# A change to a kernel

A Trainium2 kernel in Tile for eight cores. Each change is traced through the code before it is run; then its result is given, and at the end why.

## The inputs

From the reference program:

~~~python
kernel_name = 'mk_xattn_ffn_d2_seqx_r8_54e696'
~~~

The reference program's inputs, by name, type and shape, before any split over the cores:

~~~text
x: bfloat16 [32, 128, 128]
ctx_1024: bfloat16 [32, 128, 128]
L0_xattn_w_q: bfloat16 [128, 128]
L0_xattn_b_q: bfloat16 [128]
L0_xattn_w_k: bfloat16 [128, 128]
L0_xattn_b_k: bfloat16 [128]
L0_xattn_w_v: bfloat16 [128, 128]
L0_xattn_b_v: bfloat16 [128]
L0_xattn_w_o: bfloat16 [128, 128]
L0_xattn_b_o: bfloat16 [128]
L0_ffn_gate_w: bfloat16 [8, 128]
L0_ffn_expert_w: bfloat16 [8, 128, 128]
L1_xattn_Wq: bfloat16 [128, 128]
L1_xattn_bq: bfloat16 [128]
L1_xattn_Wk: bfloat16 [128, 128]
L1_xattn_bk: bfloat16 [128]
L1_xattn_Wv: bfloat16 [128, 128]
L1_xattn_bv: bfloat16 [128]
L1_xattn_Wo: bfloat16 [128, 128]
L1_xattn_bo: bfloat16 [128]
L1_ffn_router_w: bfloat16 [128, 8]
L1_ffn_gate_proj: bfloat16 [8, 128, 352]
L1_ffn_up_proj: bfloat16 [8, 128, 352]
L1_ffn_down_proj: bfloat16 [8, 352, 128]
~~~

## The kernel

This version passes the check below.

~~~python
import heapq
import numpy as np
import concourse.bass as bass
import concourse.tile as tile
from concourse import mybir
BF = mybir.dt.bfloat16
FH = mybir.dt.float16
F32 = mybir.dt.float32
U32 = mybir.dt.uint32
ACTF = mybir.ActivationFunctionType
ALU = mybir.AluOpType
PSUM = bass.MemoryType.PSUM
NB = 4
P = 128
H = 16
DH = 8
E = 8
F = 352
SCALE = float(1.0 / np.sqrt(8.0))
def input_shard_spec():
    ax = ("core_a", "core_b", "hbm")
    return {"x": (ax, None, None), "ctx_1024": (ax, None, None)}
def kernel(tc, ins, outs):
    nc = tc.nc
    out = outs[0]
    x_d, ctx_d = ins["x"], ins["ctx_1024"]
    hm = ((np.arange(P)[:, None] // DH) % 4 == np.arange(4)[None, :]).astype(np.float32)
    cst_d = nc.inline_tensor(np.concatenate([hm, np.tile(np.arange(8, dtype=np.float32), (P, 1))], axis=1), "c_f32")
    with (
        tc.tile_pool(name="const", bufs=1) as cp,
        tc.tile_pool(name="work", bufs=4) as wp,
        tc.tile_pool(name="ps", bufs=8, space=PSUM) as ps,
    ):
        def gen(shape, dt=F32):
            return ps.tile(shape, dt, name="g", tag="g")
        def wk(shape, dt, name, bufs=None):
            if bufs is None:
                return wp.tile(shape, dt, name=name, tag=name)
            return wp.tile(shape, dt, name=name, tag=name, bufs=bufs)
        cx = cp.tile([P, NB, P], BF, name="cx")
        nc.scalar.dma_start(out=cx[:], in_=ctx_d.rearrange("b t d -> t b d"))
        xb = cp.tile([P, NB, P], BF, name="xb")
        nc.sync.dma_start(out=xb[:], in_=x_d.rearrange("b t d -> t b d"))
        w0 = cp.tile([P, 4, P], BF, name="w0")
        names0 = ["L0_xattn_w_q", "L0_xattn_w_k", "L0_xattn_w_v", "L0_xattn_w_o"]
        nc.scalar.dma_start(out=w0[:, 1, :], in_=ins[names0[1]][:, :])
        cst = cp.tile([P, 12], F32, name="cst")
        nc.sync.dma_start(out=cst[:], in_=cst_d[:])
        hmask = cst[:, 0:4]
        iota8 = cst[:, 4:12]
        nc.sync.dma_start(out=w0[:, 0, :], in_=ins[names0[0]][:, :])
        nc.sync.dma_start(out=w0[:, 2, :], in_=ins[names0[2]][:, :])
        nc.sync.dma_start(out=w0[:, 3, :], in_=ins[names0[3]][:, :])
        bo = cp.tile([P, 2, P], BF, name="bo")
        nc.sync.dma_start(out=bo[:, 0, :], in_=ins["L0_xattn_b_o"][:].partition_broadcast(P))
        gw = cp.tile([E, P], BF, name="gw")
        nc.sync.dma_start(out=gw[:], in_=ins["L0_ffn_gate_w"][:, :])
        ew = cp.tile([P, E, P], BF, name="ew")
        nc.sync.dma_start(out=ew[:], in_=ins["L0_ffn_expert_w"].rearrange("e f h -> f e h"))
        w1 = cp.tile([P, 4, P], BF, name="w1")
        for i, n in enumerate(["L1_xattn_Wq", "L1_xattn_Wk", "L1_xattn_Wv", "L1_xattn_Wo"]):
            nc.sync.dma_start(out=w1[:, i, :], in_=ins[n][:, :])
        nc.sync.dma_start(out=bo[:, 1, :], in_=ins["L1_xattn_bo"][:].partition_broadcast(P))
        rw = cp.tile([P, E], BF, name="rw")
        nc.sync.dma_start(out=rw[:], in_=ins["L1_ffn_router_w"][:, :])
        wg = cp.tile([P, E * F + 32], BF, name="wg")
        wu = cp.tile([P, E * F + 32], BF, name="wu")
        nc.sync.dma_start(out=wg[:, :E * F].rearrange("d (e f) -> d e f", e=E),
                          in_=ins["L1_ffn_gate_proj"].rearrange("e d f -> d e f"))
        nc.sync.dma_start(out=wu[:, :E * F].rearrange("d (e f) -> d e f", e=E),
                          in_=ins["L1_ffn_up_proj"].rearrange("e d f -> d e f"))
        wd = cp.tile([P, E, 3, P], BF, name="wd")
        dn = ins["L1_ffn_down_proj"]
        nc.sync.dma_start(out=wd[:, :, 0, :], in_=dn[:, 0:128, :].rearrange("e f d -> f e d"))
        nc.sync.dma_start(out=wd[:, :, 1, :], in_=dn[:, 128:256, :].rearrange("e f d -> f e d"))
        nc.sync.dma_start(out=wd[:96, :, 2, :], in_=dn[:, 256:352, :].rearrange("e f d -> f e d"))
        if True:
            zero = cp.tile([P, 512], BF, name="zero")
            idb = cp.tile([P, P], BF, name="idb")
            idh = cp.tile([P, P], FH, name="idh")
            mhalf = cp.tile([P, NB], F32, name="mhalf")
            pb = cp.tile([P, 4], BF, name="pb")
            pbf = cp.tile([P, 4], F32, name="pbf")
            nc.vector.memset(zero[:], 0.0)
            nc.vector.memset(idb[:], 1.0)
            nc.vector.memset(mhalf[:], -0.5)
            nc.gpsimd.affine_select(out=idb[:], in_=idb[:], pattern=[[-1, P]], compare_op=ALU.is_equal, fill=0.0,
                                    base=0, channel_multiplier=1)
            for i, n in enumerate(["L0_xattn_b_q", "L0_xattn_b_v", "L1_xattn_bq", "L1_xattn_bv"]):
                nc.gpsimd.dma_start(out=pb[:, i:i + 1], in_=ins[n][:].unsqueeze(1))
            nc.vector.tensor_copy(idh[:], idb[:])
            warm = gen([P, 512])
            for _ in range(7):
                nc.tensor.matmul(warm[:], lhsT=zero[:, 0:P], rhs=zero[:], start=True, stop=True)
            cxT = cp.tile([P, NB, P], BF, name="cxT")
            w0T = cp.tile([P, 4, P], BF, name="w0T")
            W = [[w0T[:, i, :] for i in range(4)], [w1[:, i, :] for i in range(4)]]
            xn0 = cp.tile([P, NB, P], FH, name="xn0")
            xnT = cp.tile([P, NB, P], FH, name="xnT")
            mv0 = cp.tile([P, NB, 2], F32, name="mv0")
            rs0 = cp.tile([P, NB], F32, name="rs0")
            KT, V = [None] * 2, [None] * 2
            KT[0] = cp.tile([P, 4, NB * P], FH, name="ktm0")
            KT[1] = cp.tile([P, 4, NB * P], FH, name="ktm1")
            V[0] = cp.tile([P, NB, H, DH + 1], FH, name="v0")
            V[1] = cp.tile([P, NB, H, DH + 1], FH, name="v1")
            def stats0(b):
                st = wk([P, 6], F32, "st")
                nc.vector.bn_stats(out=st[:], in_=xb[:, b, :])
                nc.vector.bn_aggr(out=mv0[:, b, :], in_=st[:])
            def rstd0(b0, b1):
                nc.vector.tensor_scalar(rs0[:, b0:b1], mv0[:, b0:b1, 1], 1e-5, None, ALU.add)
                nc.gpsimd.tensor_tensor(rs0[:, b0:b1], rs0[:, b0:b1], mhalf[:, b0:b1], ALU.pow)
            def norm0(b):
                nc.vector.tensor_scalar(xn0[:, b, :], xb[:, b, :], mv0[:, b, 0:1], rs0[:, b:b + 1], ALU.subtract, ALU.mult)
            def transposed(src_aps, ident, dt):
                tp = gen([P, len(src_aps), P], dt)
                for i, s in enumerate(src_aps):
                    nc.tensor.transpose(tp[:, i, :], s, ident)
                return tp
            stats0(0)
            rstd0(0, 1)
            t_cx = transposed([cx[:, b, :] for b in range(NB)], idb[:], BF)
            nc.scalar.copy(cxT[:], t_cx[:])
            t_wk = transposed([w0[:, 1, :]], idb[:], BF)
            nc.vector.tensor_copy(w0T[:, 1:2, :], t_wk[:])
            t_wq = transposed([w0[:, 0, :]], idb[:], BF)
            nc.vector.tensor_copy(w0T[:, 0:1, :], t_wq[:])
            g_k = gen([P, NB * P])
            nc.tensor.matmul(g_k[:], lhsT=W[0][1], rhs=cxT[:].rearrange("p b t -> p (b t)"), start=True, stop=True)
            norm0(0)
            t_x0 = transposed([xn0[:, 0, :]], idh[:], FH)
            for j in range(2):
                nc.scalar.mul(KT[0][:, j, :], g_k[:], hmask[:, j:j + 1])
            for j in range(2, 4):
                nc.vector.tensor_scalar(KT[0][:, j, :], g_k[:], hmask[:, j:j + 1], None, ALU.mult)
                if j == 2:
                    nc.vector.tensor_copy(xnT[:, 0:1, :], t_x0[:])
            nc.gpsimd.tensor_copy(pbf[:, 0:2], pb[:, 0:2])
            for b in range(1, NB):
                stats0(b)
            rstd0(1, 4)
            t_wv = transposed([w0[:, 2, :]], idb[:], BF)
            nc.scalar.copy(w0T[:, 2:3, :], t_wv[:])
            t_wo = transposed([w0[:, 3, :]], idb[:], BF)
            def setup1():
                yield "P", 0.1
                nc.gpsimd.memset(V[0][:, :, :, DH:DH + 1], 1.0)
                g = gen([P, NB, H, DH])
                for b in range(NB):
                    nc.tensor.matmul(g[:, b, :, :].rearrange("p h d -> p (h d)"), lhsT=cxT[:, b, :], rhs=W[0][2],
                                     start=True, stop=True)
                for b in range(1, NB):
                    norm0(b)
                yield "V", 0.7
                t_x = transposed([xn0[:, b, :] for b in range(1, NB)], idh[:], FH)
                yield "P", 0.3
                nc.vector.tensor_copy(xnT[:, 1:NB, :], t_x[:])
                yield "V", 0.3
                nc.vector.tensor_copy(V[0][:, :, :, 0:DH], g[:])
                yield "V", 0.6
                nc.scalar.copy(w0T[:, 3:4, :], t_wo[:])
                yield "A", 0.2
            ewT = cp.tile([P, E, P], BF, name="ewT")
            gwT = cp.tile([P, E], BF, name="gwT")
            cmask = cp.tile([P, P], BF, name="cmask")
            def setup2():
                yield None, 2.0
                tp = gen([P, E], BF)
                nc.tensor.transpose(tp[:], gw[:], idb[:E, :E])
                nc.vector.tensor_copy(gwT[:], tp[:])
                nc.gpsimd.memset(cmask[:], 0.0)
                nc.gpsimd.affine_select(out=cmask[:], in_=cmask[:], pattern=[[1, P]], compare_op=ALU.is_ge, fill=-30000.0,
                                        base=0, channel_multiplier=-1)
                nc.gpsimd.tensor_copy(pbf[:, 2:4], pb[:, 2:4])
                nc.gpsimd.memset(wg[:, E * F:], 0.0)
                nc.gpsimd.memset(wu[:, E * F:], 0.0)
                yield "G", 1.0
                for k in range(2):
                    tp = gen([P, 4, P], BF)
                    for i in range(4):
                        nc.tensor.transpose(tp[:, i, :], ew[:, 4 * k + i, :], idb[:])
                    yield "P", 0.45
                    nc.vector.tensor_copy(ewT[:, 4 * k:4 * k + 4, :], tp[:])
                    yield "V", 0.33
                kt = cp.tile([P, NB * P], FH, name="kt1")
                g = gen([P, NB * P])
                nc.tensor.matmul(g[:], lhsT=W[1][1], rhs=cxT[:].rearrange("p b t -> p (b t)"), start=True, stop=True)
                yield "P", 0.43
                nc.scalar.copy(kt[:], g[:])
                yield "A", 0.48
                for j in range(4):
                    nc.vector.tensor_scalar(KT[1][:, j, :], kt[:], hmask[:, j:j + 1], None, ALU.mult)
                    yield "V", 0.26
                nc.gpsimd.memset(V[1][:, :, :, DH:DH + 1], 1.0)
                g = gen([P, NB, H, DH])
                for b in range(NB):
                    nc.tensor.matmul(g[:, b, :, :].rearrange("p h d -> p (h d)"), lhsT=cxT[:, b, :], rhs=W[1][2],
                                     start=True, stop=True)
                yield "P", 0.43
                nc.scalar.copy(V[1][:, :, :, 0:DH], g[:])
                yield "A", 0.48
            def layernorm(src, dst):
                st = wk([P, 6], F32, "st")
                nc.vector.bn_stats(out=st[:], in_=src)
                mv = wk([P, 2], F32, "mv")
                yield "V", 0.2
                nc.vector.bn_aggr(out=mv[:], in_=st[:])
                yield "V", 0.08
                rs = wk([P, 1], F32, "rs")
                nc.gpsimd.tensor_scalar(rs[:], mv[:, 1:2], 1e-5, None, ALU.add)
                nc.gpsimd.tensor_tensor(rs[:], rs[:], mhalf[:, 0:1], ALU.pow)
                yield "G", 0.78
                nc.vector.tensor_scalar(dst, src, mv[:, 0:1], rs[:], ALU.subtract, ALU.mult)
                yield "V", 0.3
            def attention(l, b, xT):
                q = gen([P, P])
                nc.tensor.matmul(q[:], lhsT=W[l][0], rhs=xT, start=True, stop=True)
                yield "P", 0.11
                qT = wk([P, P], FH, "qT")
                nc.vector.tensor_scalar(qT[:], q[:], pbf[:, 2 * l:2 * l + 1], None, ALU.add)
                yield "V", 0.26
                pr = wk([P, H, P], BF, "pr")
                for hf in range(2):
                    ss = []
                    for k in range(2):
                        s = gen([P, 4, P])
                        if l == 1:
                            nc.tensor.matmul(s[:], lhsT=idb[:], rhs=cmask[:].unsqueeze(1).broadcast_to([P, 4, P]),
                                             start=True, stop=False, skip_group_check=True)
                        ss.append(s)
                    for j in range(4):
                        for k in range(2):
                            r = slice(64 * hf + 32 * k, 64 * hf + 32 * k + 32)
                            nc.tensor.matmul(ss[k][:, j, :], lhsT=KT[l][r, j, b * P:(b + 1) * P], rhs=qT[r, :],
                                             start=(l == 0), stop=True, skip_group_check=True)
                    yield "P", 0.6 + 0.6 * l
                    for k in range(2):
                        g4 = 2 * hf + k
                        nc.scalar.activation(pr[:, 4 * g4:4 * g4 + 4, :], ss[k][:], ACTF.Exp, scale=SCALE)
                        yield "A", 0.48
                o = gen([P, H, DH + 1])
                for h in range(H):
                    nc.tensor.matmul(o[:, h, :], lhsT=pr[:, h, :], rhs=V[l][:, b, h, :], start=True, stop=True)
                yield "P", 0.43
                rc = wk([P, H], F32, "rc")
                nc.vector.reciprocal(rc[:], o[:, :, DH])
                on = wk([P, H, DH], FH, "on")
                nc.vector.tensor_tensor(on[:], o[:, :, 0:DH], rc[:].unsqueeze(2).broadcast_to([P, H, DH]), ALU.mult)
                yield "V", 0.5
                tp = gen([P, P], FH)
                nc.tensor.transpose(tp[:], on[:].rearrange("p h d -> p (h d)"), idh[:])
                yield "P", 0.11
                oT = wk([P, P], FH, "oT")
                nc.vector.tensor_scalar(oT[:], tp[:], pbf[:, 2 * l + 1:2 * l + 2], None, ALU.add)
                yield "V", 0.2
                y = gen([P, P])
                nc.tensor.matmul(y[:], lhsT=idb[:], rhs=bo[:, l, :], start=True, stop=False)
                if l == 0:
                    nc.tensor.matmul(y[:], lhsT=idb[:], rhs=xb[:, b, :], start=False, stop=False)
                nc.tensor.matmul(y[:], lhsT=oT[:], rhs=W[l][3], start=False, stop=True)
                yield "P", 0.33
                return y
            def transpose1(src, dst):
                tp = gen([P, P], FH)
                nc.tensor.transpose(tp[:], src, idh[:])
                yield "P", 0.11
                nc.scalar.copy(dst, tp[:])
                yield "A", 0.16
            def spread(w8, xn, dst):
                dg = wk([P, E, P], FH, "dg")
                for k in range(2):
                    nc.gpsimd.affine_select(out=dg[:, 4 * k:4 * k + 4, :], in_=w8[:, 4 * k:4 * k + 4].unsqueeze(2).broadcast_to([P, 4, P]),
                                            pattern=[[0, 4], [-1, P]], compare_op=ALU.is_equal, fill=0.0, base=0, channel_multiplier=1)
                yield "G", 1.16
                for k in range(2):
                    g = gen([P, 4, P])
                    nc.tensor.matmul(g[:].rearrange("p e t -> p (e t)"), lhsT=xn,
                                     rhs=dg[:, 4 * k:4 * k + 4, :].rearrange("p e t -> p (e t)"), start=True, stop=True)
                    yield "P", 0.43
                    if k == 0:
                        nc.scalar.copy(dst[:, 4 * k:4 * k + 4, :], g[:])
                        yield "A", 0.48
                    else:
                        nc.vector.tensor_copy(dst[:, 4 * k:4 * k + 4, :], g[:])
                        yield "V", 0.6
            x3 = cp.tile([P, NB, P], F32, name="x3")
            x3nT = cp.tile([P, NB, P], FH, name="x3nT")
            xw = [cp.tile([P, E, 2, P], FH, name="xw%d" % i) for i in range(2)]
            fin = cp.tile([P, NB, P], BF, name="fin")
            state = {"exp": 0, "router": 0}
            def batch(b):
                y = yield from attention(0, b, xnT[:, b, :])
                x1 = wk([P, P], F32, "x1")
                nc.scalar.copy(x1[:], y[:])
                xn = wk([P, P], FH, "xn")
                yield from layernorm(y[:], xn[:])
                xT = wk([P, P], FH, "xT")
                yield from transpose1(xn[:], xT[:])
                gs = gen([P, E])
                nc.tensor.matmul(gs[:], lhsT=xT[:], rhs=gwT[:], start=True, stop=True)
                yield "P", 0.05
                m8 = wk([P, 8], F32, "m8")
                nc.vector.max(out=m8[:], in_=gs[:])
                yield "V", 0.1
                i8 = wk([P, 8], U32, "i8")
                nc.vector.max_index(out=i8[:], in_max=m8[:], in_values=gs[:])
                yield "V", 0.1
                oh = wk([P, E], FH, "oh")
                nc.vector.tensor_tensor(oh[:], iota8, i8[:, 0:1].broadcast_to([P, E]), ALU.is_equal)
                yield "V", 0.1
                xe = wk([P, E, P], FH, "xe")
                yield from spread(oh[:], xn[:], xe)
                y = gen([P, P])
                nc.tensor.matmul(y[:], lhsT=xT[:], rhs=idh[:], start=True, stop=False)
                for e in range(E):
                    nc.tensor.matmul(y[:], lhsT=xe[:, e, :], rhs=ewT[:, e, :], start=False, stop=(e == E - 1))
                yield "P", 0.9
                x2 = wk([P, P], F32, "x2")
                nc.vector.tensor_tensor(x2[:], y[:], x1[:], ALU.add)
                yield "V", 0.2
                xn = wk([P, P], FH, "xn")
                yield from layernorm(x2[:], xn[:])
                xT = wk([P, P], FH, "xT")
                yield from transpose1(xn[:], xT[:])
                y = yield from attention(1, b, xT[:])
                nc.vector.tensor_tensor(x3[:, b, :], y[:], x2[:], ALU.add)
                yield "V", 0.2
                state["exp"] += 1
                xn = wk([P, P], FH, "xn")
                yield from layernorm(x3[:, b, :], xn[:])
                yield from transpose1(xn[:], x3nT[:, b, :])
                rs = gen([P, E])
                nc.tensor.matmul(rs[:], lhsT=x3nT[:, b, :], rhs=rw[:], start=True, stop=True)
                yield "P", 0.05
                m8 = wk([P, 8], F32, "m8")
                nc.vector.max(out=m8[:], in_=rs[:])
                yield "V", 0.1
                df = wk([P, 2], F32, "df")
                nc.vector.tensor_tensor(df[:, 0:1], m8[:, 0:1], m8[:, 1:2], ALU.subtract)
                nc.scalar.activation(df[:, 1:2], df[:, 0:1], ACTF.Tanh, scale=0.5)
                i8 = wk([P, 8], U32, "i8")
                nc.vector.max_index(out=i8[:], in_max=m8[:], in_values=rs[:])
                yield "V", 0.15
                oh2 = wk([P, 2, E], F32, "oh2")
                nc.vector.tensor_tensor(oh2[:], iota8.unsqueeze(1).broadcast_to([P, 2, E]),
                                        i8[:, 0:2].unsqueeze(2).broadcast_to([P, 2, E]), ALU.is_equal)
                hd = wk([P, 2, E], F32, "hd")
                yield "V", 0.1
                nc.vector.tensor_tensor(hd[:, 0, :], oh2[:, 0, :], oh2[:, 1, :], ALU.subtract)
                nc.vector.tensor_tensor(hd[:, 1, :], oh2[:, 0, :], oh2[:, 1, :], ALU.add)
                yield "V", 0.2
                w8f = wk([P, E], F32, "w8f")
                nc.vector.scalar_tensor_tensor(w8f[:], hd[:, 0, :], df[:, 1:2], hd[:, 1, :], ALU.mult, ALU.add)
                yield "V", 0.1
                w8 = wk([P, E], FH, "w8")
                nc.vector.tensor_scalar(w8[:], w8f[:], 0.5, None, ALU.mult)
                yield "V", 0.1
                yield from spread(w8[:], xn[:], xw[b // 2][:, :, b % 2, :])
                state["router"] += 1
            def moe(hf):
                while state["exp"] < NB or state["router"] < 2 * hf + 2:
                    yield None, 0.3
                xT = x3nT[:, 2 * hf:2 * hf + 2, :].rearrange("p b t -> p (b t)")
                pend = None
                y = None
                def down(u, hh):
                    for k in range(2):
                        e, i = divmod(2 * u + k, 3)
                        kk = 96 if i == 2 else 128
                        for t in range(2):
                            nc.tensor.matmul(y[:, t, :], lhsT=hh[:kk, k, 128 * t:128 * t + 128], rhs=wd[:kk, e, i, :],
                                             start=(u == 0 and k == 0 and t == 0), stop=(u == 11 and k == 1), skip_group_check=True)
                for u in range(12):
                    gp = gen([P, 2, 256])
                    for k in range(2):
                        e, i = divmod(2 * u + k, 3)
                        c = e * F + 128 * i
                        nc.tensor.matmul(gp[:, k, :], lhsT=wg[:, c:c + 128], rhs=xT, start=True, stop=True)
                    sg = wk([P, 2, 256], FH, "sg", 3)
                    nc.scalar.activation(sg[:], gp[:], ACTF.Silu)
                    up = gen([P, 2, 256])
                    for k in range(2):
                        e, i = divmod(2 * u + k, 3)
                        c = e * F + 128 * i
                        nc.tensor.matmul(up[:, k, :], lhsT=wu[:, c:c + 128],
                                         rhs=xw[hf][:, e, :, :].rearrange("p b t -> p (b t)"), start=True, stop=True)
                    yield "P", 0.55
                    hh = wk([P, 2, 256], FH, "hh", 4)
                    nc.vector.tensor_tensor(hh[:], up[:], sg[:], ALU.mult)
                    if pend is not None:
                        if y is None:
                            y = gen([P, 2, P])
                        down(*pend)
                        yield "P", 0.3
                    pend = (u, hh)
                down(*pend)
                nc.vector.tensor_tensor(fin[:, 2 * hf:2 * hf + 2, :], y[:], x3[:, 2 * hf:2 * hf + 2, :], ALU.add)
            free = {"P": 0.0, "A": 0.0, "V": 0.0, "G": 0.0, None: 0.0}
            heap = [(0.0, 8, setup1()), (0.0, 9, setup2())] + [(2.4 * b, b, batch(b)) for b in range(NB)] + [(1.0, 10, moe(0)), (1.0, 11, moe(1))]
            heapq.heapify(heap)
            while heap:
                t, k, gen_ = heapq.heappop(heap)
                try:
                    e, dt = next(gen_)
                except StopIteration:
                    continue
                if e == "P":
                    dt *= 0.6
                done = (t if e is None else max(t, free[e])) + dt
                free[e] = done
                heapq.heappush(heap, (done + 0.17, k, gen_))
        every = cp.tile([P, 8, NB * P], BF, name="every")
        with tc.collective(replica_groups=[list(range(8))], shared_outs=[every[:]], sems=1) as cc:
            (recv,) = cc.sems
            cc.remote_dma_broadcast_einops(every[:], fin[:].rearrange("p b d -> p (b d)"), remote_sem=recv, repeat="R p f -> S p R f")
            cc.wait_inc(recv, 16, acquire=[every[:]])
        nc.sync.dma_start(out=out.rearrange("(r b) t d -> t r b d", r=8),
                          in_=every[:].rearrange("p r (b d) -> p r b d", b=NB))
~~~

## The check

Each version is built for the chip and then run in the instruction-level simulator with its race detector on. The run must end, and the outputs must be finite and agree with the reference within bounds. A version can fail by a data race, a semaphore race, a deadlock, NaN or inf, wrong values, a read of memory that it has not written, or a refusal by the build. The simulator fills memory that was never written with NaN and refuses most reads of bytes that still belong to an earlier tile. Tile gives a tile its slot at its first write; tiles of one tag take their slots in the order in which the code first writes them, while other ready work may be reordered; a deadlock over slots is found when the kernel is built.

## Change 1, to the kernel above

~~~diff
--- before.py
+++ after.py
@@ -143,23 +143,30 @@
             t_wv = transposed([w0[:, 2, :]], idb[:], BF)
             nc.scalar.copy(w0T[:, 2:3, :], t_wv[:])
             t_wo = transposed([w0[:, 3, :]], idb[:], BF)
+            state = {"exp": 0, "router": 0}
+            def need(*keys):
+                while not all(state.get(k) for k in keys):
+                    yield None, 0.05
             def setup1():
-                yield "P", 0.1
                 nc.gpsimd.memset(V[0][:, :, :, DH:DH + 1], 1.0)
                 g = gen([P, NB, H, DH])
                 for b in range(NB):
                     nc.tensor.matmul(g[:, b, :, :].rearrange("p h d -> p (h d)"), lhsT=cxT[:, b, :], rhs=W[0][2],
                                      start=True, stop=True)
+                yield "P", 0.4
+                nc.vector.tensor_copy(V[0][:, :, :, 0:DH], g[:])
+                state["v0"] = 1
+                yield "V", 0.6
                 for b in range(1, NB):
                     norm0(b)
-                yield "V", 0.7
+                    yield "V", 0.22, "run"
                 t_x = transposed([xn0[:, b, :] for b in range(1, NB)], idh[:], FH)
-                yield "P", 0.3
+                yield "P", 0.2
                 nc.vector.tensor_copy(xnT[:, 1:NB, :], t_x[:])
+                state["xnT"] = 1
                 yield "V", 0.3
-                nc.vector.tensor_copy(V[0][:, :, :, 0:DH], g[:])
-                yield "V", 0.6
                 nc.scalar.copy(w0T[:, 3:4, :], t_wo[:])
+                state["wo"] = 1
                 yield "A", 0.2
             ewT = cp.tile([P, E, P], BF, name="ewT")
             gwT = cp.tile([P, E], BF, name="gwT")
@@ -169,6 +176,7 @@
                 tp = gen([P, E], BF)
                 nc.tensor.transpose(tp[:], gw[:], idb[:E, :E])
                 nc.vector.tensor_copy(gwT[:], tp[:])
+                state["gw"] = 1
                 nc.gpsimd.memset(cmask[:], 0.0)
                 nc.gpsimd.affine_select(out=cmask[:], in_=cmask[:], pattern=[[1, P]], compare_op=ALU.is_ge, fill=-30000.0,
                                         base=0, channel_multiplier=-1)
@@ -182,6 +190,7 @@
                         nc.tensor.transpose(tp[:, i, :], ew[:, 4 * k + i, :], idb[:])
                     yield "P", 0.45
                     nc.vector.tensor_copy(ewT[:, 4 * k:4 * k + 4, :], tp[:])
+                    state["ew%d" % k] = 1
                     yield "V", 0.33
                 kt = cp.tile([P, NB * P], FH, name="kt1")
                 g = gen([P, NB * P])
@@ -199,6 +208,7 @@
                                      start=True, stop=True)
                 yield "P", 0.43
                 nc.scalar.copy(V[1][:, :, :, 0:DH], g[:])
+                state["kv1"] = 1
                 yield "A", 0.48
             def layernorm(src, dst):
                 st = wk([P, 6], F32, "st")
@@ -216,13 +226,17 @@
             def attention(l, b, xT):
                 q = gen([P, P])
                 nc.tensor.matmul(q[:], lhsT=W[l][0], rhs=xT, start=True, stop=True)
-                yield "P", 0.11
+                yield "P", 0.06
                 qT = wk([P, P], FH, "qT")
-                nc.vector.tensor_scalar(qT[:], q[:], pbf[:, 2 * l:2 * l + 1], None, ALU.add)
-                yield "V", 0.26
+                if l == 0:
+                    nc.vector.tensor_scalar(qT[:], q[:], pbf[:, 2 * l:2 * l + 1], None, ALU.add)
+                    yield "V", 0.26
+                else:
+                    nc.scalar.activation(qT[:], q[:], ACTF.Identity, bias=pbf[:, 2 * l:2 * l + 1])
+                    yield "A", 0.25
                 pr = wk([P, H, P], BF, "pr")
+                ss = []
                 for hf in range(2):
-                    ss = []
                     for k in range(2):
                         s = gen([P, 4, P])
                         if l == 1:
@@ -232,17 +246,19 @@
                     for j in range(4):
                         for k in range(2):
                             r = slice(64 * hf + 32 * k, 64 * hf + 32 * k + 32)
-                            nc.tensor.matmul(ss[k][:, j, :], lhsT=KT[l][r, j, b * P:(b + 1) * P], rhs=qT[r, :],
+                            nc.tensor.matmul(ss[2 * hf + k][:, j, :], lhsT=KT[l][r, j, b * P:(b + 1) * P], rhs=qT[r, :],
                                              start=(l == 0), stop=True, skip_group_check=True)
-                    yield "P", 0.6 + 0.6 * l
-                    for k in range(2):
-                        g4 = 2 * hf + k
-                        nc.scalar.activation(pr[:, 4 * g4:4 * g4 + 4, :], ss[k][:], ACTF.Exp, scale=SCALE)
-                        yield "A", 0.48
-                o = gen([P, H, DH + 1])
-                for h in range(H):
-                    nc.tensor.matmul(o[:, h, :], lhsT=pr[:, h, :], rhs=V[l][:, b, h, :], start=True, stop=True)
-                yield "P", 0.43
+                    yield ("P", 0.4 + 0.5 * l) if hf == 0 else ("P", 0.4 + 0.5 * l, "bg")
+                o = None
+                for g4 in range(4):
+                    nc.scalar.activation(pr[:, 4 * g4:4 * g4 + 4, :], ss[g4][:], ACTF.Exp, scale=SCALE)
+                    yield ("A", 0.48, "run") if g4 < 3 else ("A", 0.48)
+                    if o is None:
+                        yield from need("kv1" if l else "v0")
+                        o = gen([P, H, DH + 1])
+                    for h in range(4 * g4, 4 * g4 + 4):
+                        nc.tensor.matmul(o[:, h, :], lhsT=pr[:, h, :], rhs=V[l][:, b, h, :], start=True, stop=True)
+                    yield ("P", 0.12) if g4 == 3 else ("P", 0.12, "bg")
                 rc = wk([P, H], F32, "rc")
                 nc.vector.reciprocal(rc[:], o[:, :, DH])
                 on = wk([P, H, DH], FH, "on")
@@ -250,72 +266,81 @@
                 yield "V", 0.5
                 tp = gen([P, P], FH)
                 nc.tensor.transpose(tp[:], on[:].rearrange("p h d -> p (h d)"), idh[:])
-                yield "P", 0.11
-                oT = wk([P, P], FH, "oT")
-                nc.vector.tensor_scalar(oT[:], tp[:], pbf[:, 2 * l + 1:2 * l + 2], None, ALU.add)
-                yield "V", 0.2
                 y = gen([P, P])
                 nc.tensor.matmul(y[:], lhsT=idb[:], rhs=bo[:, l, :], start=True, stop=False)
                 if l == 0:
                     nc.tensor.matmul(y[:], lhsT=idb[:], rhs=xb[:, b, :], start=False, stop=False)
+                yield "P", 0.18
+                oT = wk([P, P], FH, "oT")
+                if l == 0:
+                    nc.vector.tensor_scalar(oT[:], tp[:], pbf[:, 2 * l + 1:2 * l + 2], None, ALU.add)
+                    yield "V", 0.2
+                else:
+                    nc.scalar.activation(oT[:], tp[:], ACTF.Identity, bias=pbf[:, 2 * l + 1:2 * l + 2])
+                    yield "A", 0.25
+                yield from need("wo")
                 nc.tensor.matmul(y[:], lhsT=oT[:], rhs=W[l][3], start=False, stop=True)
-                yield "P", 0.33
+                yield "P", 0.06
                 return y
             def transpose1(src, dst):
                 tp = gen([P, P], FH)
                 nc.tensor.transpose(tp[:], src, idh[:])
-                yield "P", 0.11
+                yield "P", 0.06
                 nc.scalar.copy(dst, tp[:])
                 yield "A", 0.16
-            def spread(w8, xn, dst):
+            def diagonals(w8):
                 dg = wk([P, E, P], FH, "dg")
                 for k in range(2):
                     nc.gpsimd.affine_select(out=dg[:, 4 * k:4 * k + 4, :], in_=w8[:, 4 * k:4 * k + 4].unsqueeze(2).broadcast_to([P, 4, P]),
                                             pattern=[[0, 4], [-1, P]], compare_op=ALU.is_equal, fill=0.0, base=0, channel_multiplier=1)
-                yield "G", 1.16
-                for k in range(2):
-                    g = gen([P, 4, P])
-                    nc.tensor.matmul(g[:].rearrange("p e t -> p (e t)"), lhsT=xn,
-                                     rhs=dg[:, 4 * k:4 * k + 4, :].rearrange("p e t -> p (e t)"), start=True, stop=True)
-                    yield "P", 0.43
-                    if k == 0:
-                        nc.scalar.copy(dst[:, 4 * k:4 * k + 4, :], g[:])
-                        yield "A", 0.48
-                    else:
-                        nc.vector.tensor_copy(dst[:, 4 * k:4 * k + 4, :], g[:])
-                        yield "V", 0.6
+                    yield ("G", 0.58, "run") if k == 0 else ("G", 0.58)
+                return dg
             x3 = cp.tile([P, NB, P], F32, name="x3")
             x3nT = cp.tile([P, NB, P], FH, name="x3nT")
             xw = [cp.tile([P, E, 2, P], FH, name="xw%d" % i) for i in range(2)]
             fin = cp.tile([P, NB, P], BF, name="fin")
-            state = {"exp": 0, "router": 0}
             def batch(b):
+                if b:
+                    yield from need("xnT")
                 y = yield from attention(0, b, xnT[:, b, :])
                 x1 = wk([P, P], F32, "x1")
                 nc.scalar.copy(x1[:], y[:])
+                yield "A", 0.16, "bg"
                 xn = wk([P, P], FH, "xn")
                 yield from layernorm(y[:], xn[:])
                 xT = wk([P, P], FH, "xT")
                 yield from transpose1(xn[:], xT[:])
+                yield from need("gw", "ew0", "ew1")
                 gs = gen([P, E])
                 nc.tensor.matmul(gs[:], lhsT=xT[:], rhs=gwT[:], start=True, stop=True)
                 yield "P", 0.05
                 m8 = wk([P, 8], F32, "m8")
                 nc.vector.max(out=m8[:], in_=gs[:])
-                yield "V", 0.1
+                yield "V", 0.08
                 i8 = wk([P, 8], U32, "i8")
                 nc.vector.max_index(out=i8[:], in_max=m8[:], in_values=gs[:])
-                yield "V", 0.1
+                ys = wk([P, E, P], FH, "xe")
+                yv = []
+                for k in range(2):
+                    g = gen([P, 4, P])
+                    nc.tensor.matmul(g[:].rearrange("p e t -> p (e t)"), lhsT=xT[:],
+                                     rhs=ewT[:, 4 * k:4 * k + 4, :].rearrange("p e t -> p (e t)"), start=True, stop=True)
+                    yv.append(g)
+                yield "P", 0.43, "bg"
+                yield "V", 0.08
                 oh = wk([P, E], FH, "oh")
                 nc.vector.tensor_tensor(oh[:], iota8, i8[:, 0:1].broadcast_to([P, E]), ALU.is_equal)
-                yield "V", 0.1
-                xe = wk([P, E, P], FH, "xe")
-                yield from spread(oh[:], xn[:], xe)
+                yield "V", 0.08
+                nc.scalar.copy(ys[:, 0:4, :], yv[0][:])
+                yield "A", 0.48, "bg"
+                nc.vector.tensor_copy(ys[:, 4:8, :], yv[1][:])
+                yield "V", 0.6, "bg"
+                dg = yield from diagonals(oh[:])
                 y = gen([P, P])
-                nc.tensor.matmul(y[:], lhsT=xT[:], rhs=idh[:], start=True, stop=False)
+                nc.tensor.matmul(y[:], lhsT=idh[:], rhs=xn[:], start=True, stop=False)
                 for e in range(E):
-                    nc.tensor.matmul(y[:], lhsT=xe[:, e, :], rhs=ewT[:, e, :], start=False, stop=(e == E - 1))
-                yield "P", 0.9
+                    nc.tensor.matmul(y[:], lhsT=dg[:, e, :], rhs=ys[:, e, :], start=False, stop=(e == E - 1))
+                yield "P", 0.5
                 x2 = wk([P, P], F32, "x2")
                 nc.vector.tensor_tensor(x2[:], y[:], x1[:], ALU.add)
                 yield "V", 0.2
@@ -323,6 +348,7 @@
                 yield from layernorm(x2[:], xn[:])
                 xT = wk([P, P], FH, "xT")
                 yield from transpose1(xn[:], xT[:])
+                yield from need("kv1")
                 y = yield from attention(1, b, xT[:])
                 nc.vector.tensor_tensor(x3[:, b, :], y[:], x2[:], ALU.add)
                 yield "V", 0.2
@@ -335,28 +361,40 @@
                 yield "P", 0.05
                 m8 = wk([P, 8], F32, "m8")
                 nc.vector.max(out=m8[:], in_=rs[:])
-                yield "V", 0.1
+                yield "V", 0.08
+                i8 = wk([P, 8], U32, "i8")
+                nc.vector.max_index(out=i8[:], in_max=m8[:], in_values=rs[:])
                 df = wk([P, 2], F32, "df")
                 nc.vector.tensor_tensor(df[:, 0:1], m8[:, 0:1], m8[:, 1:2], ALU.subtract)
+                yield "V", 0.2
                 nc.scalar.activation(df[:, 1:2], df[:, 0:1], ACTF.Tanh, scale=0.5)
-                i8 = wk([P, 8], U32, "i8")
-                nc.vector.max_index(out=i8[:], in_max=m8[:], in_values=rs[:])
-                yield "V", 0.15
+                yield "A", 0.1, "bg"
                 oh2 = wk([P, 2, E], F32, "oh2")
                 nc.vector.tensor_tensor(oh2[:], iota8.unsqueeze(1).broadcast_to([P, 2, E]),
                                         i8[:, 0:2].unsqueeze(2).broadcast_to([P, 2, E]), ALU.is_equal)
                 hd = wk([P, 2, E], F32, "hd")
+                nc.gpsimd.tensor_tensor(hd[:, 0, :], oh2[:, 0, :], oh2[:, 1, :], ALU.subtract)
+                nc.gpsimd.tensor_tensor(hd[:, 1, :], oh2[:, 0, :], oh2[:, 1, :], ALU.add)
                 yield "V", 0.1
-                nc.vector.tensor_tensor(hd[:, 0, :], oh2[:, 0, :], oh2[:, 1, :], ALU.subtract)
-                nc.vector.tensor_tensor(hd[:, 1, :], oh2[:, 0, :], oh2[:, 1, :], ALU.add)
-                yield "V", 0.2
+                yield "G", 0.35
                 w8f = wk([P, E], F32, "w8f")
                 nc.vector.scalar_tensor_tensor(w8f[:], hd[:, 0, :], df[:, 1:2], hd[:, 1, :], ALU.mult, ALU.add)
-                yield "V", 0.1
                 w8 = wk([P, E], FH, "w8")
                 nc.vector.tensor_scalar(w8[:], w8f[:], 0.5, None, ALU.mult)
-                yield "V", 0.1
-                yield from spread(w8[:], xn[:], xw[b // 2][:, :, b % 2, :])
+                yield "V", 0.3
+                dg = yield from diagonals(w8[:])
+                for k in range(2):
+                    g = gen([P, 4, P])
+                    nc.tensor.matmul(g[:].rearrange("p e t -> p (e t)"), lhsT=xn[:],
+                                     rhs=dg[:, 4 * k:4 * k + 4, :].rearrange("p e t -> p (e t)"), start=True, stop=True)
+                    yield "P", 0.22
+                    dst = xw[b // 2][:, 4 * k:4 * k + 4, b % 2, :]
+                    if k == 0:
+                        nc.scalar.copy(dst, g[:])
+                        yield "A", 0.48, "bg"
+                    else:
+                        nc.vector.tensor_copy(dst, g[:])
+                        yield "V", 0.6
                 state["router"] += 1
             def moe(hf):
                 while state["exp"] < NB or state["router"] < 2 * hf + 2:
@@ -402,14 +440,12 @@
             while heap:
                 t, k, gen_ = heapq.heappop(heap)
                 try:
-                    e, dt = next(gen_)
+                    e, dt, *kind = next(gen_)
                 except StopIteration:
                     continue
-                if e == "P":
-                    dt *= 0.6
                 done = (t if e is None else max(t, free[e])) + dt
                 free[e] = done
-                heapq.heappush(heap, (done + 0.17, k, gen_))
+                heapq.heappush(heap, (t if kind == ["bg"] else done if kind == ["run"] else done + 0.17, k, gen_))
         every = cp.tile([P, 8, NB * P], BF, name="every")
         with tc.collective(replica_groups=[list(range(8))], shared_outs=[every[:]], sems=1) as cc:
             (recv,) = cc.sems
~~~

### Trace

1. Hunks in order.
 - `state` moves up and `need(*keys)` is added. `setup1` is reordered: V[0] matmuls (one "g" bank), copy to V[0], `norm0`, t_x, then t_wo. Flags v0, xnT, wo are set.
 - `setup2` sets gw, ew0, ew1, kv1.
 - `attention`: four `ss` tiles are filled before the Exps; the `o` matmuls are split by g4; y's first matmuls move before oT; for l=1 qT and oT move to ScalarE Identity.
 - `spread` becomes `diagonals` (dg only). In `batch`, L0 expert products go to `ys` (tag "xe") and are then selected by dg; hd moves to GpSimd; the xw fill is inlined.
 - The heap loop takes an optional third item, "bg" or "run".

2. Python plumbing. `e, dt, *kind = next(gen_)` accepts pairs and triples. "bg" re-pushes at t, "run" at done, a pair at done + 0.17. Keys k are 0-3 and 8-11, each generator sits in the heap once, so generators are never compared. `state` exists before `setup1` is called. Can `need` spin for ever? Each trip costs 0.05 + 0.17, and neither `setup1` nor `setup2` contains a `need`, so both run out and set every flag. `moe` waits on exp and router, which batches still increment. This closes.

3. Emission order of producers, since a reader emitted before its writer would see unwritten bytes. Batch 0 pops first (key 0 below 8) and reads xnT[:, 0], w0T 0, KT[0] and pbf[:, 0:2], all emitted earlier. At its first `o` matmul, `need("v0")` holds until after `nc.vector.tensor_copy(V[0]...)`; the memset of column DH precedes that. W[0][3] is held by `need("wo")`, set after the copy of t_wo. Batches 1-3 hold on xnT. gwT and both halves of ewT are held by `need("gw", "ew0", "ew1")`. For l=1, kv1 is set last in `setup2`, after cmask, pbf[:, 2:4], KT[1] and V[1]. Every moved read has its writer printed ahead of it.

4. Score tiles. `ss = []` is now outside the hf loop, so indices are hf=0: 0,1; hf=1: 2,3, and `ss[2 * hf + k]` agrees. Row slice for hf=1, k=1 is 96:128, and Exp uses g4 = 3 = 2*1+1: pr[:, 12:16]. Each s is [128, 4, 128] fp32 = 2048 bytes, one bank. Can two row tiles write one bank? s index i receives only row tile 32i, plus, for l=1, the full-height mask matmul that uses all rows. Tile positions therefore stay one per bank. The l=1 mask sets the bits over all 512 columns with start=True, and later matmuls use start=False in that private bank.

5. Split `o`. Sixteen heads × 9 × 4 = 576 bytes, one bank. Each head's matmul has start=True, which the Trainium skill's PSUM page says clears bits over the whole bank but not data; each head is a single complete matmul, so nothing accumulated is lost. `reciprocal` is emitted after g4 = 3, so it depends on all heads. y: the bo matmul starts, xb and oT·W follow with start=False; other PE work in between goes to other live tiles and so other banks. The sum is intact.

6. PSUM slots: can eight "g" tiles deadlock? Two overlapping attentions can reach 4 + 4 scores plus two `o`, which is 10 live in code order. What frees each? A score is freed by its Exp, needing only pr (four slots, one live per batch). `o` needs scores written before it. q needs qT; tp needs oT; attention's y needs oT and then layernorm work tiles; gs needs max and max_index; each `yv` needs a copy into ys. None needs a PSUM tile of its own batch taken later. Only moe's y does, through gp and up of later units, and there are at most two of those, as in the printed, unchanged `moe`.

7. Does tag order undermine step 6? A pr is first written by Exp 0, and hf=1's "bg" re-push at t puts that Exp almost directly after the last scores, so pr order follows score order closely. In an overlap, the batch that already ran Exp 0 owns its pr, and Exps 1-3 need no slot. A wedge would need all eight holders behind another batch's later tile; starts 2.4 apart and four batches make no such chain visible. It stays a small residual, not a finding.

8. SBUF work slots with bufs=4: xn's first use now ends at `rhs=xn[:]` in the L0 expert sum, before the second xn of that batch. dg has one live per batch, as do xe, xT, x1, x2, m8, i8, df, hd. Four batches fit four slots. ys keeps the shape and tag of the old xe, so space does not grow.

9. Is the L0 expert algebra the same? Before: xe held xnᵀ masked per expert, and y = xn + Σ xeᵀ·ewT. Now ys[:, e] = xT.T @ ewT_e = xn·ewT_e in [t, f]; dg[:, e] is diagonal in s,t with value oh[s, e]; `lhsT=dg, rhs=ys` gives masked rows. `lhsT=idh, rhs=xn` gives xn, where the old code used xT.T @ I. ys rounds to fp16, as the old xe did, and unselected experts contribute 0 × finite. rhs is 4 × 128 = 512 columns, one bank. Both halves of ys are written (0:4 by ScalarE, 4:8 by VectorE).

10. New operands. ScalarE Identity reads q (fp32 PSUM) or tp (fp16 PSUM) with an fp32 [P,1] bias from pbf and writes fp16 SBUF; the PSUM page lets ScalarE read any dtype, and the ScalarE page gives func(scale·in + bias), equal to the old add. GpSimd hd subtract/add uses oh2 and hd, all fp32 SBUF, no PSUM. `max_index` moves ahead of df with m8 and rs already written. The xw destinations are the same [P, 4, P] slices for both k. The xn·dg matmuls use the third xn, still live.

11. Concurrency. Every cross-engine pair above goes through Tile tiles, hd from Pool to VectorE and df from ScalarE included, so their waits are generated. The collective at the tail is untouched, and fin's writers are unchanged, so no semaphore moved.

12. Weighing: no certain fault. The riskiest change is four simultaneous score banks per attention against eight slots; it closes on `nc.scalar.activation(pr[:, 4 * g4:4 * g4 + 4, :], ss[g4][:], ...)`, which frees each bank without a new PSUM tile. The riskiest read, V[0] in `o`, closes on `yield from need("kv1" if l else "v0")`. The forecast is that the version passes, with a slot deadlock at build as the leading alternative.

Verdict before the run: it passes the check (chance of passing: 86 in 100).

### Result

The version passed the check.

## Why change 1 passed

A near version read memory that it had not written, or went out of bounds:

~~~text
concourse.bass_interp.WorkerFailure: Worker process crashed during simulation: 1 (exit code 1), 2 (exit code 1), 3 (exit code 1), 4 (exit code 1), 5 (exit code 1), 6 (exit code 1), 7 (exit code 1), 8 (exit code 1)
Worker 1 raised RuntimeError: Attempt to read data for sbuf tensor v0_167 (id: 32) accessed memory that's partially uninitialized
(The other workers' errors are in this exception's `raised`, and on stderr.)
~~~

From that version to this one (the hunks that bear on the fault; 7 others are left out):

~~~diff
--- before.py
+++ after.py
@@ -144,6 +144,9 @@
             nc.scalar.copy(w0T[:, 2:3, :], t_wv[:])
             t_wo = transposed([w0[:, 3, :]], idb[:], BF)
+            state = {"exp": 0, "router": 0}
+            def need(*keys):
+                while not all(state.get(k) for k in keys):
+                    yield None, 0.05
             def setup1():
-                yield "P", 0.1
                 nc.gpsimd.memset(V[0][:, :, :, DH:DH + 1], 1.0)
                 g = gen([P, NB, H, DH])
@@ -151,14 +154,18 @@
                     nc.tensor.matmul(g[:, b, :, :].rearrange("p h d -> p (h d)"), lhsT=cxT[:, b, :], rhs=W[0][2],
                                      start=True, stop=True)
+                yield "P", 0.4
+                nc.vector.tensor_copy(V[0][:, :, :, 0:DH], g[:])
+                state["v0"] = 1
+                yield "V", 0.6
                 for b in range(1, NB):
                     norm0(b)
-                yield "V", 0.7
+                    yield "V", 0.22, "run"
                 t_x = transposed([xn0[:, b, :] for b in range(1, NB)], idh[:], FH)
-                yield "P", 0.3
+                yield "P", 0.2
                 nc.vector.tensor_copy(xnT[:, 1:NB, :], t_x[:])
+                state["xnT"] = 1
                 yield "V", 0.3
-                nc.vector.tensor_copy(V[0][:, :, :, 0:DH], g[:])
-                yield "V", 0.6
                 nc.scalar.copy(w0T[:, 3:4, :], t_wo[:])
+                state["wo"] = 1
                 yield "A", 0.2
             ewT = cp.tile([P, E, P], BF, name="ewT")
@@ -245,4 +255,5 @@
                     yield ("A", 0.48, "run") if g4 < 3 else ("A", 0.48)
                     if o is None:
+                        yield from need("kv1" if l else "v0")
                         o = gen([P, H, DH + 1])
                     for h in range(4 * g4, 4 * g4 + 4):
~~~

The easiest break was the new early read of V[0]. After the first Exp, the `o` matmuls take `rhs=V[l][:, b, h, :]`. Previously both pairs of Exps had been emitted first. The code decides this case: reads are emitted in the order in which the heap pops generators, so the writer's line must be popped first.

The passing version keeps this right with `yield from need("kv1" if l else "v0")`. `state["v0"] = 1` is set only after `nc.vector.tensor_copy(V[0][:, :, :, 0:DH], g[:])`, which now also comes earlier in `setup1`.

The near version lacks both. Traced by hand (not run), its batch 0 reaches the `o` matmuls at heap time 1.71. `setup1` has emitted the memset of column DH at 0.33 but emits the copy only at 2.57. Eight of the nine columns per head are then unwritten, which fits the message's `v0_167` and "partially uninitialized".

In the passing order the copy is emitted at 0.63, before batch 0's scores, so the gate need not spin there; it holds the order whatever the time estimates. Once the copy is emitted first, Tile generates the wait.

The score slots are the other risk: each bank is freed by its Exp, which needs no later PSUM tile.

On a chip. No chip run of this version is shown, and a pass in the simulator leaves that open.

The trace in hindsight. The forecast was right. Step 3 decided it, by pairing the first `o` matmul with `need("v0")` and the copy before the flag.

Step 4 has a false conclusion: "Tile positions therefore stay one per bank". For l=1 three of the four score banks take two: the full-height mask matmul with `lhsT=idb[:]`, which starts at row 0, then the 32-row tile at 32i; for i = 0 both start at row 0. That step itself describes the mask matmul.

Step 6 overcounts with "10 live in code order". An attention takes `o` only after Exp 0, the only reader of its first score, so two attentions hold at most eight score and `o` tiles in code order. Its release argument does not rest on that count.

Step 9 is wrong that `ys` rounds "as the old xe did". The old `xe` held zeros and values of the fp16 `xn`, which fp16 stores exactly, so rounding the expert products to fp16 is new; the pass shows only that the outputs stay within the bounds.

Step 7 left the slot order as a likelihood and not a proof. The pass settles that the build finds no slot deadlock; it also settles in the simulator the operands of step 10 and the expert reordering of step 9.

To carry over. When a change to a generator-scheduled kernel moves a read earlier and its writer is emitted in another generator, check that an explicit flag set after the writer's line gates the read, because estimated times alone may emit the read first.
